# A change to a kernel

A Trainium2 kernel in raw Bass. Each change is traced through the code before it is run; then its result is given, and at the end why.

## The inputs

From the reference program:

~~~python
kernel_name = 'mk_decoder_preln_d1_seqx_r8_404d3a'
~~~

The reference program's inputs, by name, type and shape:

~~~text
x: float32 [4, 256, 256]
ctx_2048: float32 [4, 256, 256]
L0_attn_w_qkv: float32 [768, 256]
L0_attn_w_o: float32 [256, 256]
L0_ffn_w1: float32 [1024, 256]
L0_ffn_b1: float32 [1024]
L0_ffn_w2: float32 [256, 1024]
L0_ffn_b2: float32 [256]
~~~

## The kernel

This version passes the check below. Parts that the changes do not touch are left out, as marked.

~~~python
from contextlib import ExitStack
import concourse.bass as bass
from concourse import mybir
ALU = mybir.AluOpType
ACT = mybir.ActivationFunctionType
AX = mybir.AxisListType
F32 = mybir.dt.float32
F32R = mybir.dt.float32r
BF16 = mybir.dt.bfloat16
P = 128
MAXROW = 96
NEG = -1.0e30
ROUND = 12582912.0
EPS_LN = 1e-5
EPS_RMS = 1e-6
EPS_Q = 1e-5
S_RING = 2
# ... lines 18 to 20 left out
        self.u, self.kind, self.b, self.c, self.heads, self.first = u, kind, b, c, heads, first
        self.end = first + heads
def plan(B):
    units, first = [], 0
    for kind, heads in (("self", 8), ("cross", 4)):
        for b in range(B):
            for c in range(2):
                units.append(Unit(len(units), kind, b, c, heads, first))
                first += heads
    n1 = 2 * B
    dense = {u: [] for u in range(-1, len(units) + 3)}
    for b in range(1, B):
        dense[2 * b - 2].append(("qkv", b))
# ... lines 34 to 50 stand in the diff
    H2 = 8
    HD2 = S // H2
    INNER = w1.shape[0]
    C = S // P
    J = INNER // P
    SCALE1 = float(HD) ** -0.5
    SCALE2 = float(HD2) ** -0.5
    HC = H // 2
    R1, R2 = HD, HD2
    assert C == 2 and D == 2 * P and 3 * R2 == MAXROW and 3 * R1 <= MAXROW
    units, dense, stack_slot = plan(B)
    NU = len(units)
    gen_of, n = {}, 0
    def count(piece):
        nonlocal n
        for i in range(GEN_USES[piece[0]]):
            gen_of[piece + (i,)] = n
            n += 1
# ... lines 69 to 74 stand in the diff
        for piece in dense[u]:
            count(piece)
    with ExitStack() as stack:
        def sb(name, shape, dt=F32):
            return stack.enter_context(nc.sbuf_tensor(name, shape, dt))
        def sem(name):
            return stack.enter_context(nc.semaphore(name))
        ps_s = stack.enter_context(nc.psum_tensor("ps_s", [P, S_RING, 512], F32))
        ps_t = stack.enter_context(nc.psum_tensor("ps_t", [P, T_RING, 512], F32))
        ps_v = stack.enter_context(nc.psum_tensor("ps_v", [P, 512], F32))
        ps_g = stack.enter_context(nc.psum_tensor("ps_g", [P, 2, 512], F32))
# ... lines 86 to 94 stand in the diff
        wo_raw = sb("wo_raw", [P, 2, D])
        wqkv_t = sb("wqkv_t", [P, 2, 3 * D])
        wo_t = sb("wo_t", [P, 2, D])
        w_raw = sb("w_raw", [P, INNER * D // P])
        w_sign = sb("w_sign", [P, INNER * D // P], BF16)
        w1_t = sb("w1_t", [P, 2, INNER], BF16)
        w2_t = sb("w2_t", [P, J, D], BF16)
        w_abs = sb("w_abs", [P, 2])
        w_mean = sb("w_mean", [P, 2])
        b1_all = sb("b1_all", [P, INNER])
        b2_all = sb("b2_all", [P, D])
        stats = sb("stats", [P, 3, B, C, 6])
        mv = sb("mv", [P, 3, B, C, 2])
        var_e = sb("var_e", [P, 3, B, C])
        rstd = sb("rstd", [P, 3, B, C])
# ... lines 110 to 114 left out
        k_hi = sb("k_hi", [P, C, S], F32R)
        k_lo = sb("k_lo", [P, C, S], F32R)
        v_pad = sb("v_pad", [P, 2, C, H, 32])
        q_st = sb("q_st", [P, 2, HC, C, S], F32R)
        k_st = sb("k_st", [P, 2, HC, C, S], F32R)
# ... lines 120 to 126 stand in the diff
        y2_lo = sb("y2_lo", [P, C, D], F32R)
        ctx_raw = sb("ctx_raw", [P, 2, C, D])
        ctx_t = sb("ctx_t", [P, B, 2, S])
        ctx_st = sb("ctx_st", [MAXROW, H2, D])
        def cross(st, b):
            return st[:, b // 2].rearrange("p (b h) c t -> p b (h c) t", b=2)[:, b % 2]
        def cross_free(eng, b):
            eng.wait_ge(s["t_full"], units[2 * (B - 2 + b // 2) + 1].end)
        y3_q = sb("y3_q", [P, C, D], BF16)
        y3_t = sb("y3_t", [P, 2, S], BF16)
        sc = sb("sc", [P, B, 16, C])
        hid = v_pad[:].rearrange("p a c h e -> p a (c h e)")
        junk = sb("junk", [P, INNER], BF16)
        h_q = w_sign[:].rearrange("p (c i) -> p c i", c=C)
        h_m = w_raw[:, 0:INNER]
        y3 = w_raw[:, INNER:INNER + C * D].rearrange("p (c f) -> p c f", c=C)
# ... lines 143 to 157 stand in the diff
            s[name] = [sem(f"{name}{b}") for b in range(B)]
        x_in = [s[f"x_in{b}"] for b in range(B)]
        row_in = [s["row_in0"], s["row_in1"]]
        gen_full = [s["gen_full0"], s["gen_full1"]]
        gen_free = [s["gen_free0"], s["gen_free1"]]
        def gen(piece, i=0):
            k = gen_of[piece + (i,)]
            return k, ps_g[:, k % 2, :]
        def wait_gen_free(eng, k):
            if k >= 2:
                eng.wait_ge(gen_free[k % 2], k // 2)
        def wait_gen_done(eng, piece, i=0):
            k = gen_of[piece + (i,)]
            eng.wait_ge(gen_free[k % 2], k // 2 + 1)
        def wait_gen_full(eng, k):
            eng.wait_ge(gen_full[k % 2], k // 2 + 1)
# ... lines 174 to 187 left out
        l_seq = {(0, b): b + 1 for b in range(B)}
# ... lines 189 to 194 left out
        def _(sp):
            def load_ctx(b):
                if b >= 2:
                    wait_gen_done(sp, ("ctx_t", b - 2))
                sp.dma_start(ctx_raw[:, b % 2], ctx[b].rearrange("(c p) n -> p c n", p=P)).then_inc(s["ctx_in"][b], 16)
                if b >= 1:
                    sp.wait_ge(s["k2_ready"], b)
                for g in range(3):
# ... lines 203 to 208 stand in the diff
                                                       ((k_hi, k_lo, k_hi), k_st, "k_stacked"))):
                    wait_gen_done(sp, ("qkv", b), 1 + i)
                    for g, part in enumerate(parts):
                        sp.dma_start(
                            st[R1 * g:R1 * (g + 1), b % 2].bitcast(F32), part[:].bitcast(F32)
                        ).then_inc(s[done][b], 16)
            def y2_store(b):
                sp.wait_ge(s["y2_hi_ready"], b + 1)
                sp.dma_start(scratch[b, 0].rearrange("(c p) f -> p c f", p=P),
                             y2_hi[:].bitcast(F32)).then_inc(s["y2_out"][b], 16)
                sp.wait_ge(s["y2_lo_ready"], b + 1)
# ... lines 220 to 227 left out
            def max_rows(un):
                wait_gen_done(sp, ("max", un.u))
                if un.kind == "self":
                    dst = q_st[MAXROW:MAXROW + 1, un.b % 2, :, un.c, :]
                else:
                    dst = cross(q_st, un.b)[MAXROW:MAXROW + 1, 4 * un.c:4 * un.c + 4, :]
                sp.dma_start(dst.bitcast(F32), neg[0:un.heads, un.u % 2].bitcast(F32)).then_inc(row_in[un.u % 2], 16)
            sp.dma_start(xs[:, 0], x[0].rearrange("(c p) f -> p c f", p=P)).then_inc(x_in[0], 16)
            sp.dma_start(wq_raw[:], w_qkv.rearrange("(o p) f -> p o f", p=P)).then_inc(s["wqkv_in"], 16)
            for b in range(1, B):
                sp.dma_start(xs[:, b], x[b].rearrange("(c p) f -> p c f", p=P)).then_inc(x_in[b], 16)
# ... lines 239 to 245 stand in the diff
            sp.dma_start(b2_all[:], bass.AP(tensor=b2.tensor, offset=b2.offset, ap=[[0, P], [1, D]])).then_inc(s["bias_in"], 16)
            for u in range(-1, NU + 3):
                for b in stack_slot.get(u, ()):
                    y2_stack(b)
                if u + 1 < NU:
                    max_rows(units[u + 1])
# ... lines 252 to 258 stand in the diff
                    if piece == "w1_t":
                        sp.wait_ge(s["sign_done"], 1)
                        sp.dma_start(w_raw[:].rearrange("p (o f) -> p o f", o=C),
                                     w2.rearrange("(o p) f -> p o f", p=P)).then_inc(s["w2_in"], 16)
                    if piece == "ffn_down":
                        for c in range(C):
                            wait_gen_done(sp, ("ffn_down", b), C + c)
                            sp.dma_start(out[b, c * P:(c + 1) * P, :], xs[:, b, c, :]).then_inc(s["out_stored"], 16)
            sp.wait_ge(s["out_stored"], 16 * B * C)
        @block.gpsimd
        def _(pool):
            steps = [0]
            def link(ins):
                steps[0] += 1
# ... lines 273 to 311 stand in the diff
                        pool.tensor_tensor(y2_lo[:], y2[:], y2_hi[:].bitcast(F32), ALU.subtract).then_inc(s["y2_lo_ready"], 1)
# ... lines 313 to 327 stand in the diff
            def link(ins):
                steps[0] += 1
                ins.then_inc(s["act_step"], 1)
                act.wait_ge(s["act_step"], steps[0])
            def weights(w, w_in, col, t_dst):
# ... lines 333 to 335 left out
                for i in range(2):
                    k, tile = gen((w, 0), i)
                    wait_gen_full(act, k)
                    act.activation(t_dst(i), tile.bitcast(BF16).rearrange("p (j o) -> p j o", j=J),
                                   ACT.Copy).then_inc(gen_free[k % 2], 1)
            def qkv(b):
                k, tile = gen(("qkv", b), 0)
                wait_gen_full(act, k)
                act.activation(x_t[:], tile.rearrange("p (f t) -> p f t", f=2), ACT.Copy).then_inc(gen_free[k % 2], 1)
                for i, (hi, stacked, ready) in enumerate(((q_hi, "q_stacked", "q_hi_ready"), (k_hi, "k_stacked", "k_hi_ready"))):
                    k, tile = gen(("qkv", b), 1 + i)
                    wait_gen_full(act, k)
                    if b >= 1:
                        act.wait_ge(s[stacked][b - 1], 48)
                    act.activation(hi[:], tile.rearrange("p (c t) -> p c t", c=C), ACT.Copy).then_inc(s[ready], 1)
                k, tile = gen(("qkv", b), 3)
                wait_gen_full(act, k)
# ... lines 353 to 359 stand in the diff
                act.activation(dst[:, :, :, 1, HD:2 * HD], src[:, :, :, 1, :], ACT.Copy).then_inc(gen_free[k % 2], 1)
            def exps(un):
                if un.u >= 2:
                    act.wait_ge(s["pv_full"], un.u - 1)
                for i in range(un.heads):
                    t = un.first + i
                    act.wait_ge(s["t_full"], t + 1)
# ... lines 367 to 376 stand in the diff
                                   accum_out=sc[:, b, 10, c:c + 1]).then_inc(s["sq_done"], 1)
                    act.wait_ge(s["sq_done"], C * b + c + 1)
            def piece_of(piece, b):
                if piece == "qkv":
                    qkv(b)
                if piece == "wo_t":
                    k, tile = gen((piece, 0))
                    wait_gen_full(act, k)
                    act.activation(wo_t[:], tile.rearrange("p (e o) -> p e o", e=2), ACT.Copy).then_inc(gen_free[k % 2], 1)
                if piece == "w1_t":
                    weights("w1_t", "w1_in", 0, lambda i: w1_t[:, i, :].rearrange("p (j o) -> p j o", j=J))
                if piece == "w2_t":
                    weights("w2_t", "w2_in", 1, lambda i: w2_t[:, :, i * P:(i + 1) * P])
                    k, tile = gen((piece, 0), 2)
                    wait_gen_full(act, k)
                    act.activation(w_mean[:], tile[:, 0:2], ACT.Copy, scale=1.0 / (INNER * D)).then_inc(gen_free[k % 2], 1)
                if piece == "ctx_t":
# ... lines 394 to 407 stand in the diff
                        act.activation(h_t[:, c], tile.bitcast(BF16).rearrange("p (j t) -> p j t", j=J),
                                       ACT.Copy).then_inc(gen_free[k % 2], 1)
            for i in range(3):
                k, tile = gen(("wqkv_t", 0), i)
                wait_gen_full(act, k)
                src = tile.rearrange("p (f o) -> p f o", f=2)
                dst = wqkv_t[:, :, i * D:(i + 1) * D]
                if i < 2:
                    for f in range(2):
                        last = act.activation(dst[:, f].rearrange("p (c d h) -> p c h d", c=C, d=HD),
                                              src[:, f].rearrange("p (c h d) -> p c h d", c=C, d=HD), ACT.Copy)
                else:
                    last = act.activation(dst, src, ACT.Copy)
# ... lines 421 to 426 stand in the diff
                    piece_of(piece, b)
        @block.vector
        def _(dve):
            steps = [0]
            def link(ins):
# ... lines 432 to 441 stand in the diff
                dve.tensor_scalar(var_e[:, l, b, :], mv[:, l, b, :, 1], EPS_LN, None, ALU.add).then_inc(s["var_ready"], 1)
            def normalise(l, b, dst):
                dve.wait_ge(s["rstd_ready"], l_seq[(l, b)])
                for c in range(C):
                    last = dve.tensor_scalar(dst[:, c, :], xs[:, b, c, :], mv[:, l, b, c, 0:1],
                                             rstd[:, l, b, c:c + 1], ALU.subtract, ALU.mult)
                return last
            def norm1(b):
                if b >= 1:
                    wait_gen_done(dve, ("qkv", b - 1))
                normalise(0, b, y1).then_inc(s["y1_ready"], 1)
            def qkv(b):
                for i, (hi, lo, stacked, ready) in enumerate((
                        (q_hi, q_lo, "q_stacked", "q_hi_ready"),
                        (k_hi, k_lo, "k_stacked", "k_hi_ready"))):
                    k, tile = gen(("qkv", b), 1 + i)
                    wait_gen_full(dve, k)
                    dve.wait_ge(s[ready], b + 1)
                    if b >= 1:
                        dve.wait_ge(s[stacked][b - 1], 48)
                    dve.tensor_tensor(lo[:], tile.rearrange("p (c t) -> p c t", c=C), hi[:].bitcast(F32),
# ... lines 463 to 480 stand in the diff
                if un.u >= 2:
# ... lines 482 to 503 stand in the diff
                if b >= 1:
                    dve.wait_ge(s["y2_out"][b - 1], 32)
                dve.tensor_copy(y2_hi[:], y2[:]).then_inc(s["y2_hi_ready"], 1)
            def hi_context(b):
# ... lines 508 to 587 stand in the diff
                        ffn_norm(b)
                    if piece == "ffn_up":
# ... lines 590 to 597 stand in the diff
                k, tile = gen(piece, i)
                wait_gen_free(pe, k)
                if idn is identb:
                    tile = tile.bitcast(BF16)
                at = 0
                for src, rows in blocks:
                    last = pe.transpose(tile[0:rows, at:at + P], src, idn[:])
                    at += P
                last.then_inc(gen_full[k % 2], 1)
            def products(piece, i, groups):
                k, tile = gen(piece, i)
                wait_gen_free(pe, k)
                for a, e, terms in groups:
                    for j, (lhs, rhs) in enumerate(terms):
                        last = pe.matmul(tile[:, a:e], lhs, rhs, start=(j == 0), stop=(j == len(terms) - 1))
                last.then_inc(gen_full[k % 2], 1)
            def qkv(b):
                pe.wait_ge(s["y1_ready"], b + 1)
                turns(("qkv", b), 0, [(y1[:, c, f * P:(f + 1) * P], P) for f in range(2) for c in range(C)])
                wait_gen_done(pe, ("qkv", b))
# ... lines 618 to 624 left out
            def scores(un, i):
                h = un.first + i
                q, k = stack_tiles(un)[i]
                if h >= S_RING:
# ... lines 629 to 639 stand in the diff
                q, k = stack_tiles(un)[i]
                if t >= T_RING:
                    pe.wait_ge(s["exp_done"], t - T_RING + 1)
# ... lines 643 to 657 stand in the diff
                        for r in range(2):
                            for n in range(2):
                                for g in range(4):
# ... lines 661 to 665 left out
                                    last = pe.matmul(ps_v[32 * g:32 * g + 32, a:o + 256], lhs, rhs,
                                                     start=(r == 0 and n == 0), stop=(r == 1 and n == 1))
                    else:
                        for n in range(2):
                            for g in range(4):
                                at = (4 * un.c + g) * 32
                                lhs = ones[:, 0:32] if den else ctx_t[:, un.b, n, at:at + 32]
                                last = pe.matmul(ps_v[32 * g:32 * g + 32, o:o + 256], lhs,
                                                 prob(un, g)[:, n * 256:(n + 1) * 256], start=(n == 0), stop=(n == 1))
                last.then_inc(s["pv_full"], 1)
            def piece_of(piece, b):
# ... lines 677 to 686 left out
                if piece == "w2_t":
                    pe.wait_ge(s["sign_done"], 2)
                    w = w_sign[:].rearrange("p (c j q) -> p c j q", c=C, j=J)
                    for c in range(C):
                        turns((piece, 0), c, [(w[:, c, j, :], P) for j in range(J)], identb)
                    products((piece, 0), 2, [(0, 2, [(ones[:], w_abs[:])])])
                if piece == "ctx_t":
                    pe.wait_ge(s["ctx_in"][b], 16)
# ... lines 695 to 713 stand in the diff
                        pe.wait_ge(s["hq_ready"], C * b + c + 1)
                        turns((piece, b), c, [(h_q[:, c, j * P:(j + 1) * P], P) for j in range(J)], identb)
                    wait_gen_done(pe, ("w2_t", 0), 1)
# ... lines 717 to 719 left out
            pe.wait_ge(s["const_ready"], 1)
# ... lines 721 to 723 left out
            wait_gen_done(pe, ("wqkv_t", 0), 2)
            qkv(0)
            for u in range(-1, NU + 3):
                un = units[u] if 0 <= u < NU else None
                nx = units[u + 1] if u + 1 < NU else None
                if nx and nx.kind == "self" and nx.c == 0:
                    pe.wait_ge(s["q_stacked"][nx.b], 48)
                    pe.wait_ge(s["k_stacked"][nx.b], 48)
                if nx and nx.kind == "cross" and nx.c == 0:
                    pe.wait_ge(s["q2_in"][nx.b], 48)
                    pe.wait_ge(s["k2_ready"], nx.b + 1)
                if un:
                    pe.wait_ge(row_in[u % 2], 16 * (u // 2 + 1))
                for i in range(8):
                    if un and i < un.heads:
# ... lines 739 to 744 stand in the diff
                    turns(("max", nx.u), 0, [(mx[:, nx.u % 2, m * step:(m + 1) * step], step) for m in range(2)])
                for piece, b in dense[u]:
                    piece_of(piece, b)
# ... lines 748 to 750 left out
def kernel(**inputs):
# ... lines 752 to 756 left out
    for name in _INS:
        a = np.ascontiguousarray(inputs[name])
        arrays[f"in_{name}"] = a
        args.append(nc.dram_tensor(f"in_{name}", a.shape, mybir.dt.from_np(a.dtype), kind="ExternalInput").ap())
# ... lines 761 to 766 left out
~~~

## The check

Each version is built for the chip and then run in the instruction-level simulator with its race detector on. The run must end, and the outputs must be finite and agree with the reference within bounds. A version can fail by a data race, a semaphore race, a deadlock, NaN or inf, wrong values, a read of memory that it has not written, or a refusal by the build. The simulator fills memory that was never written with NaN and refuses most reads of bytes that still belong to an earlier tile.

## Change 1, to the kernel above

~~~diff
--- before.py
+++ after.py
@@ -34,17 +34,19 @@
     dense[-1].append(("wo_t", 0))
     for b in range(B):
         dense[2 * b + 3].append(("proj", b))
+        dense[2 * b + 4].append(("norm2", b))
         dense[n1 - 2 + b].append(("ctx_t", b))
-        dense[n1 + 2 * b + 2].append(("ffn_norm", b))
-        dense[n1 + 2 * b + 3].append(("ffn_up", b))
-        dense[n1 + 2 * b + 4].append(("ffn_down", b))
+    for b in range(B):
+        last = n1 + 2 * b + 1
+        dense[last + 1].append(("ffn_norm", b))
+        dense[last + 2].append(("ffn_up", b))
+        dense[last + 3].append(("ffn_down", b))
     dense[1].append(("w1_t", 0))
     dense[3].append(("w2_t", 0))
-    stack_slot = {n1 - 2 + b: [b] for b in range(B - 1)}
-    stack_slot[n1 + 2] = [B - 1]
+    stack_slot = {n1 - 2: [0], n1 - 1: [1], n1 + 1: [2], n1 + 3: [3]}
     return units, dense, stack_slot
-GEN_USES = {"wqkv_t": 3, "wo_t": 1, "ctx_t": 1, "w1_t": 2, "w2_t": 3, "qkv": 4, "proj": 1,
-            "ffn_norm": 1, "ffn_up": 4, "ffn_down": 4}
+GEN_USES = {"wqkv_t": 3, "wo_t": 1, "ctx_t": 1, "w1_t": 2, "w2_t": 3, "qkv": 4, "proj": 1, "norm2": 0,
+            "ffn_norm": 0, "ffn_up": 5, "ffn_down": 4}
 def decoder(nc, x, ctx, w_qkv, w_o, w1, b1, w2, b2, out, scratch):
     B, S, D = x.shape
     H, HD = 16, D // 16
@@ -69,6 +71,10 @@
     count(("wqkv_t", 0))
     count(("qkv", 0))
     for u in range(-1, NU + 3):
+        if 0 < u <= NU:
+            for i in range(2):
+                gen_of[("den", u - 1, i)] = n
+                n += 1
         if u + 1 < NU:
             gen_of[("max", u + 1, 0)] = n
             n += 1
@@ -86,9 +92,9 @@
         xs = sb("xs", [P, B, C, D])
         ident = sb("ident", [P, P])
         identb = sb("identb", [P, P], BF16)
-        mask_s = sb("mask_s", [P, P], BF16)
-        mask_t = sb("mask_t", [P, P], BF16)
-        half = sb("half", [P, 2])
+        identr = sb("identr", [P, P], F32R)
+        mask = sb("mask", [P, C, P], F32R)
+        expo = sb("expo", [P, 2, 2])
         ones = sb("ones", [P, P])
         pair_ones = sb("pair_ones", [P, 2, 32])
         wq_raw = sb("wq_raw", [P, 6, D])
@@ -120,7 +126,9 @@
         mx = sb("mx", [P, 2, 16])
         neg = sb("neg", [HC, 2, S], F32R)
         probs = sb("probs", [P, 2, HC * 384])
-        rec = sb("rec", [P, S])
+        summed = sb("summed", [P, 2, 512])
+        rec = sb("rec", [P, C, 8])
+        rec_rows = sb("rec_rows", [P, C, P])
         ret = sb("ret", [P, S])
         attn_t = sb("attn_t", [P, 2, C, S])
         y2_hi = sb("y2_hi", [P, C, D], F32R)
@@ -143,15 +151,15 @@
         y3_m = w_raw[:, INNER + C * D:INNER + 2 * C * D].rearrange("p (c f) -> p c f", c=C)
         h_t = sb("h_t", [P, C, J, P], BF16)
         names = """x2b_ready x_in0 x_in1 x_in2 x_in3 wqkv_in wo_in w1_in w2_in bias_in
-            const_ready const_step pads_ready
+            const_ready const_step pads0_ready pads1_ready mask_done sum_ready rec_ready
             gen_full0 gen_full1 gen_free0 gen_free1
-            s_full s_free t_full exp_done pv_full pv_free
+            s_full s_free t_full exp_done pv_full attended
               sign_done
             y1_ready  q_hi_ready  k_hi_ready  v_ready
              row_in0 row_in1
             var_ready rstd_ready y2_hi_ready y2_lo_ready k2_hi_ready k2_ready
-             scale1_in scale1_out  y3q_ready   gelu_done sq_done
-            scale2_in scale2_out hq_ready   out_stored
+             peak1_ready scale1_out  y3q_ready   gelu_done sq_done
+            peak2_ready scale2_out round2_done hq_ready   out_stored
             dve_step act_step pool_step""".split()
         s = {name: sem(name) for name in names}
         for name in ("q_stacked", "k_stacked", "ctx_in", "ctx_st_in", "y2_out", "q2_in"):
@@ -203,6 +211,8 @@
                     sp.dma_start(ctx_st[R2 * g:R2 * (g + 1)],
                                  ctx[b].rearrange("(h d) n -> d h n", d=R2)).then_inc(s["ctx_st_in"][b], 16)
             def restack(b):
+                if b == 1:
+                    sp.wait_ge(s["pads1_ready"], 2)
                 if b >= 2:
                     sp.wait_ge(s["t_full"], units[2 * (b - 2) + 1].end)
                 for i, (parts, st, done) in enumerate((((q_hi, q_hi, q_lo), q_st, "q_stacked"),
@@ -239,7 +249,7 @@
             sp.dma_start(wo_raw[:], w_o.rearrange("(o p) f -> p o f", p=P)).then_inc(s["wo_in"], 16)
             sp.dma_start(w_raw[:].rearrange("p (o f) -> p o f", o=J),
                          w1.rearrange("(o p) f -> p o f", p=P)).then_inc(s["w1_in"], 16)
-            sp.wait_ge(s["pads_ready"], 2)
+            sp.wait_ge(s["pads0_ready"], 2)
             restack(0)
             load_ctx(0)
             sp.dma_start(b1_all[:], bass.AP(tensor=b1.tensor, offset=b1.offset, ap=[[0, P], [1, INNER]])).then_inc(s["bias_in"], 16)
@@ -252,7 +262,7 @@
                 for piece, b in dense[u]:
                     if piece == "qkv":
                         restack(b)
-                    if piece == "proj":
+                    if piece == "norm2":
                         y2_store(b)
                     if piece == "ctx_t" and b + 1 < B:
                         load_ctx(b + 1)
@@ -273,39 +283,68 @@
                 ins.then_inc(s["pool_step"], 1)
                 pool.wait_ge(s["pool_step"], steps[0])
             pool.memset(ident[:], 0.0).then_inc(s["const_step"], 1)
-            pool.memset(half[:], -0.5)
-            pool.memset(mask_s[:], 0.0).then_inc(s["const_step"], 1)
-            pool.memset(mask_t[:], 0.0).then_inc(s["const_step"], 1)
+            pool.memset(expo[:, 0, :], -0.5)
+            pool.memset(expo[:, 1, :], -1.0)
             pool.memset(ones[:], 1.0)
             pool.memset(pair_ones[:], 0.0).then_inc(s["const_step"], 1)
-            pool.wait_ge(s["const_step"], 4)
+            pool.memset(h_m[:, 0:P], 0.0).then_inc(s["const_step"], 1)
+            pool.wait_ge(s["const_step"], 3)
             link(pool.affine_select(out=ident[:], in_=ident[:], compare_op=ALU.not_equal, fill=1.0, base=0,
-                               pattern=[[-1, P]], channel_multiplier=1))
+                                    pattern=[[-1, P]], channel_multiplier=1))
             pool.tensor_copy(identb[:], ident[:])
-            pool.affine_select(out=mask_s[:], in_=mask_s[:], compare_op=ALU.is_ge, fill=NEG, base=0,
-                               pattern=[[-1, P]], channel_multiplier=1)
-            pool.affine_select(out=mask_t[:], in_=mask_t[:], compare_op=ALU.is_ge, fill=NEG, base=0,
-                               pattern=[[1, P]], channel_multiplier=-1)
+            pool.tensor_copy(identr[:], ident[:])
+            for c in range(C):
+                pool.affine_select(out=mask[:, c, :], in_=h_m[:, 0:P], compare_op=ALU.is_ge, fill=NEG, base=0,
+                                   pattern=[[-1, P]], channel_multiplier=1)
             pool.memset(pair_ones[:, 0, 0:16], 1.0)
             pool.memset(pair_ones[:, 1, 16:32], 1.0).then_inc(s["const_ready"], 1)
+            link(pool.memset(k_st[:, 0].bitcast(F32), 0.0))
+            link(pool.memset(k_st[MAXROW:MAXROW + 1, 0].bitcast(F32), 1.0))
+            pool.sem_inc(s["pads0_ready"], 1)
             splits = [0]
             def lo_context(b):
                 pool.wait_ge(s["k2_hi_ready"], b + 1)
                 k2 = cross(k_st, b)[R2:2 * R2]
                 pool.wait_ge(s["y2_lo_ready"], splits[0])
+                pool.wait_ge(s["mask_done"], masks[0])
                 pool.tensor_tensor(k2, ctx_st[R2:2 * R2], k2.bitcast(F32), ALU.subtract).then_inc(s["k2_ready"], 1)
                 pool.wait_ge(s["k2_ready"], b + 1)
+            masks = [0]
+            def causal(un):
+                for i in range(0, un.heads, 2):
+                    pool.wait_ge(s["exp_done"], un.first + i + 2)
+                    p = probs[:, un.u % 2, i * 384:(i + 2) * 384].rearrange("p (h w) -> p h w", h=2)[:, :, 0:2 * P]
+                    p = p.rearrange("p h (c m) -> p h c m", c=C)
+                    pool.affine_select(out=p, in_=p, compare_op=ALU.is_ge, fill=0.0, base=0,
+                                       pattern=[[0, 2], [0, C], [1, P]], channel_multiplier=-1).then_inc(s["mask_done"], 1)
+                    masks[0] += 1
             def inverse_root(l, b):
                 pool.wait_ge(s["var_ready"], l_seq[(l, b)])
-                pool.tensor_tensor(rstd[:, l, b, :], var_e[:, l, b, :], half[:], ALU.pow).then_inc(s["rstd_ready"], 1)
+                pool.tensor_tensor(rstd[:, l, b, :], var_e[:, l, b, :], expo[:, 0, :], ALU.pow).then_inc(s["rstd_ready"], 1)
+            def quant_scale(b, peak, rms, root_dim, w, g, a):
+                v = sc[:, b]
+                link(pool.tensor_tensor(v[:, 3, :], v[:, peak, :], v[:, rms, :], ALU.mult))
+                link(pool.tensor_scalar(v[:, 4, :], v[:, 3, :], 1.0 / root_dim, EPS_Q, ALU.mult, ALU.max))
+                link(pool.tensor_tensor(v[:, 5, :], v[:, 4, :], expo[:, 1, :], ALU.pow))
+                link(pool.tensor_scalar(v[:, a, :], v[:, 4, :], w_mean[:, w:w + 1], 1.0 / 127.0, ALU.mult, ALU.mult))
+                link(pool.tensor_tensor(v[:, 3, :], v[:, 5, :], v[:, rms, :], ALU.mult))
+                return pool.tensor_scalar(v[:, g, :], v[:, 3, :], 127.0 / root_dim, None, ALU.mult)
             for b in range(B):
                 inverse_root(0, b)
+                if b == 0:
+                    link(pool.memset(k_st[:, 1].bitcast(F32), 0.0))
+                    link(pool.memset(k_st[MAXROW:MAXROW + 1, 1].bitcast(F32), 1.0))
+                    pool.sem_inc(s["pads1_ready"], 1)
             for u in range(-1, NU + 3):
+                if 0 <= u < NU and units[u].kind == "self":
+                    causal(units[u])
                 for piece, b in dense[u]:
+                    v = sc[:, b]
                     if piece == "ctx_t":
                         lo_context(b)
                     if piece == "proj":
                         inverse_root(1, b)
+                    if piece == "norm2":
                         pool.wait_ge(s["y2_hi_ready"], b + 1)
                         if b >= 1:
                             pool.wait_ge(s["y2_out"][b - 1], 32)
@@ -313,15 +352,24 @@
                         splits[0] = b + 1
                     if piece == "ffn_norm":
                         inverse_root(2, b)
-                        pool.wait_ge(s["scale1_in"], b + 1)
-                        pool.tensor_tensor(sc[:, b, 1, :], sc[:, b, 0, :], half[:], ALU.pow).then_inc(s["scale1_out"], 1)
-                        pool.wait_ge(s["bias_in"], 32)
+                        pool.wait_ge(s["rstd_ready"], l_seq[(2, b)])
+                        link(pool.tensor_tensor(v[:, 3, :], mv[:, 2, b, :, 1], rstd[:, 2, b, :], ALU.mult))
+                        link(pool.tensor_tensor(v[:, 4, :], v[:, 3, :], rstd[:, 2, b, :], ALU.mult))
+                        link(pool.tensor_scalar(v[:, 0, :], v[:, 4, :], EPS_RMS, None, ALU.add))
+                        link(pool.tensor_tensor(v[:, 1, :], v[:, 0, :], expo[:, 0, :], ALU.pow))
+                        if b == 0:
+                            wait_gen_done(pool, ("w2_t", 0), 2)
+                            pool.wait_ge(s["bias_in"], 32)
+                        pool.wait_ge(s["peak1_ready"], b + 1)
+                        quant_scale(b, 2, 1, D ** 0.5, 0, 6, 9).then_inc(s["scale1_out"], 1)
                         for c in range(C):
                             pool.tensor_tensor(xs[:, b, c, :], xs[:, b, c, :], b2_all[:], ALU.add).then_inc(s["x2b_ready"], 1)
                     if piece == "ffn_up":
-                        for c in range(C):
-                            pool.wait_ge(s["scale2_in"], C * b + c + 1)
-                            pool.tensor_tensor(sc[:, b, 8, c:c + 1], sc[:, b, 7, c:c + 1], half[:, 0:1], ALU.pow).then_inc(s["scale2_out"], 1)
+                        pool.wait_ge(s["sq_done"], C * (b + 1))
+                        link(pool.tensor_scalar(v[:, 7, :], v[:, 10, :], 1.0 / INNER, EPS_RMS, ALU.mult, ALU.add))
+                        link(pool.tensor_tensor(v[:, 8, :], v[:, 7, :], expo[:, 0, :], ALU.pow))
+                        pool.wait_ge(s["peak2_ready"], C * (b + 1))
+                        quant_scale(b, 11, 8, INNER ** 0.5, 1, 12, 13).then_inc(s["scale2_out"], 1)
         @block.scalar
         def _(act):
             steps = [0]
@@ -353,7 +401,7 @@
                 if b >= 2:
                     act.wait_ge(s["pv_full"], 2 * b - 2)
                 if b == 0:
-                    act.wait_ge(s["pads_ready"], 2)
+                    act.wait_ge(s["pads1_ready"], 1)
                 dst = v_pad[:, b % 2].rearrange("p t (g r) e -> p t g r e", r=2)
                 src = tile.rearrange("p (t g r d) -> p t g r d", t=C, r=2, d=HD)
                 act.activation(dst[:, :, :, 0, 0:HD], src[:, :, :, 0, :], ACT.Copy)
@@ -367,10 +415,15 @@
                     src = ps_t[:, t % T_RING, P:512] if un.kind == "self" else ps_t[:, t % T_RING, :]
                     act.activation(prob(un, i), src, ACT.Exp,
                                    scale=SCALE1 if un.kind == "self" else SCALE2).then_inc(s["exp_done"], 1)
+            def sums(un):
+                act.wait_ge(s["pv_full"], un.u + 1)
+                if un.u >= 2:
+                    act.wait_ge(s["attended"], un.u - 1)
+                act.activation(summed[:, un.u % 2], ps_v[:], ACT.Copy).then_inc(s["sum_ready"], 1)
             def ffn_up(b):
                 for c in range(C):
                     for i in range(2):
-                        wait_gen_done(act, ("ffn_up", b), 2 * c + i)
+                        wait_gen_done(act, ("ffn_up", b), 1 + 2 * c + i)
                     act.activation(hid[:, c, :], hid[:, c, :], ACT.Gelu).then_inc(s["gelu_done"], 1)
                     act.wait_ge(s["gelu_done"], C * b + c + 1)
                     act.activation(junk[:], hid[:, c, :], ACT.Square,
@@ -394,14 +447,17 @@
                     k, tile = gen((piece, b))
                     wait_gen_full(act, k)
                     act.activation(ctx_t[:, b], tile.rearrange("p (k t) -> p k t", k=2), ACT.Copy).then_inc(gen_free[k % 2], 1)
-                if piece == "ffn_norm":
+                if piece == "ffn_up":
                     k, tile = gen((piece, b))
                     wait_gen_full(act, k)
                     act.activation(y3_t[:], tile[:, 0:256].bitcast(BF16).rearrange("p (f t) -> p f t", f=2),
                                    ACT.Copy).then_inc(gen_free[k % 2], 1)
-                if piece == "ffn_up":
                     ffn_up(b)
                 if piece == "ffn_down":
+                    act.wait_ge(s["scale2_out"], b + 1)
+                    for c in range(C):
+                        act.activation(hid[:, c, :], hid[:, c, :], ACT.Copy, scale=sc[:, b, 12, c:c + 1],
+                                       bias=ROUND).then_inc(s["round2_done"], 1)
                     for c in range(C):
                         k, tile = gen((piece, b), c)
                         wait_gen_full(act, k)
@@ -421,6 +477,8 @@
                 last.then_inc(gen_free[k % 2], 1)
             qkv(0)
             for u in range(-1, NU + 3):
+                if 0 < u <= NU:
+                    sums(units[u - 1])
                 if 0 <= u < NU:
                     exps(units[u])
                 for piece, b in dense[u]:
@@ -432,10 +490,9 @@
                 steps[0] += 1
                 ins.then_inc(s["dve_step"], 1)
                 dve.wait_ge(s["dve_step"], steps[0])
+            def row_stats(l, b, c):
+                return dve.bn_stats(stats[:, l, b, c, :], xs[:, b, c, :])
             def variance(l, b):
-                for c in range(C):
-                    last = dve.bn_stats(stats[:, l, b, c, :], xs[:, b, c, :])
-                link(last)
                 for c in range(C):
                     last = dve.bn_aggr(mv[:, l, b, c, :], stats[:, l, b, c, :])
                 link(last)
@@ -463,18 +520,17 @@
                                       ALU.subtract).then_inc(gen_free[k % 2], 1)
                 if b + 1 < B:
                     norm1(b + 1)
-            def maxima(un):
-                for i in range(un.heads):
-                    h = un.first + i
-                    dve.wait_ge(s["s_full"], h + 1)
-                    tile = ps_s[:, h % S_RING, :]
-                    if un.kind == "self":
-                        dve.tensor_reduce(mx[:, un.u % 2, i:i + 1], tile[:, 0:P], AX.X, ALU.max)
-                        last = dve.tensor_reduce(mx[:, un.u % 2, 8 + i:9 + i], tile[:, 256:512], AX.X, ALU.max)
-                    else:
-                        last = dve.tensor_reduce(mx[:, un.u % 2, 0:8].rearrange("p (m h) -> p m h", m=2)[:, :, i],
-                                                 tile.rearrange("p (m n) -> p m n", m=2), AX.X, ALU.max)
-                    last.then_inc(s["s_free"], 1)
+            def maximum(un, i):
+                h = un.first + i
+                dve.wait_ge(s["s_full"], h + 1)
+                tile = ps_s[:, h % S_RING, :]
+                if un.kind == "self":
+                    dve.tensor_reduce(mx[:, un.u % 2, i:i + 1], tile[:, 0:P], AX.X, ALU.max)
+                    last = dve.tensor_reduce(mx[:, un.u % 2, 8 + i:9 + i], tile[:, 256:512], AX.X, ALU.max)
+                else:
+                    last = dve.tensor_reduce(mx[:, un.u % 2, 0:8].rearrange("p (m h) -> p m h", m=2)[:, :, i],
+                                             tile.rearrange("p (m n) -> p m n", m=2), AX.X, ALU.max)
+                last.then_inc(s["s_free"], 1)
             def negated(un):
                 k, tile = gen(("max", un.u))
                 wait_gen_full(dve, k)
@@ -482,22 +538,39 @@
                     dve.wait_ge(row_in[un.u % 2], 16 * (un.u // 2))
                 dve.tensor_scalar(neg[0:un.heads, un.u % 2], tile[0:un.heads, 0:256], -1.0, None,
                                   ALU.mult).then_inc(gen_free[k % 2], 1)
+            def denominators(un):
+                k, tile = gen(("den", un.u), 0)
+                wait_gen_full(dve, k)
+                step = P // un.heads
+                dve.reciprocal(rec[:, :, 0:un.heads], tile[:, 0:256].rearrange("p (c h d) -> p c h d", c=C, d=step)[:, :, :, 0]
+                               ).then_inc(gen_free[k % 2], 1)
+                wait_gen_done(dve, ("den", un.u), 0)
+                dve.tensor_copy(rec_rows[:].rearrange("p c (h d) -> p c h d", d=step),
+                                rec[:, :, 0:un.heads].unsqueeze(3).to_broadcast([P, C, un.heads, step])
+                                ).then_inc(s["rec_ready"], 1)
             def attended(un):
-                dve.wait_ge(s["pv_full"], un.u + 1)
-                link(dve.reciprocal(rec[:], ps_v[:, 256:512]))
-                if un.kind == "self":
-                    dve.tensor_tensor(attn_t[:, un.b % 2, un.c, :], ps_v[:, 0:256], rec[:], ALU.mult).then_inc(s["pv_free"], 1)
-                else:
-                    dve.tensor_tensor(ret[:], ps_v[:, 0:256], rec[:], ALU.mult).then_inc(s["pv_free"], 1)
-                    dve.wait_ge(s["pv_free"], un.u + 1)
+                k, tile = gen(("den", un.u), 1)
+                wait_gen_full(dve, k)
+                dst = attn_t[:, un.b % 2, un.c, :] if un.kind == "self" else ret[:]
+                dve.tensor_tensor(dst, tile[:, 0:256], summed[:, un.u % 2, 0:256], ALU.mult).then_inc(gen_free[k % 2], 1)
+                wait_gen_done(dve, ("den", un.u), 1)
+                if un.kind == "cross":
                     link(dve.tensor_tensor(xs[:, un.b, un.c, :], xs[:, un.b, un.c, :], ret[:], ALU.add))
+                    link(row_stats(2, un.b, un.c))
+                    if un.c == C - 1:
+                        variance(2, un.b)
+                dve.sem_inc(s["attended"], 1)
             def proj(b):
                 k, tile = gen(("proj", b))
                 wait_gen_full(dve, k)
                 dve.tensor_tensor(xs[:, b], tile.rearrange("p (c f) -> p c f", c=C), xs[:, b],
                                   ALU.add).then_inc(gen_free[k % 2], 1)
                 wait_gen_done(dve, ("proj", b))
+                for c in range(C):
+                    last = row_stats(1, b, c)
+                link(last)
                 variance(1, b)
+            def norm2(b):
                 if b >= 1:
                     dve.wait_ge(s["y2_lo_ready"], b)
                 link(normalise(1, b, y2))
@@ -508,80 +581,72 @@
                 dve.wait_ge(s["ctx_st_in"][b], 48)
                 cross_free(dve, b)
                 dve.tensor_copy(cross(k_st, b)[0:MAXROW], ctx_st[:]).then_inc(s["k2_hi_ready"], 1)
-            def quant_scale(b, cs, rms, peak, root_dim, w, g, a):
+            def ffn_norm(b):
+                link(normalise(2, b, y3))
+                dve.tensor_reduce(sc[:, b, 2, :], y3, AX.X, ALU.max, apply_absolute_value=True).then_inc(s["peak1_ready"], 1)
+            def ffn_up(b):
                 v = sc[:, b]
-                link(dve.tensor_tensor(v[:, 3, cs], v[:, peak, cs], v[:, rms, cs], ALU.mult))
-                link(dve.tensor_scalar(v[:, 4, cs], v[:, 3, cs], 1.0 / root_dim, EPS_Q, ALU.mult, ALU.max))
-                link(dve.reciprocal(v[:, 5, cs], v[:, 4, cs]))
-                link(dve.tensor_scalar(v[:, a, cs], v[:, 4, cs], w_mean[:, w:w + 1], 1.0 / 127.0, ALU.mult, ALU.mult))
-                link(dve.tensor_tensor(v[:, 3, cs], v[:, 5, cs], v[:, rms, cs], ALU.mult))
-                link(dve.tensor_scalar(v[:, g, cs], v[:, 3, cs], 127.0 / root_dim, None, ALU.mult))
-            def ffn_norm(b):
-                v = sc[:, b]
-                variance(2, b)
-                link(normalise(2, b, y3))
-                link(dve.tensor_tensor(v[:, 3, :], mv[:, 2, b, :, 1], rstd[:, 2, b, :], ALU.mult))
-                link(dve.tensor_tensor(v[:, 4, :], v[:, 3, :], rstd[:, 2, b, :], ALU.mult))
-                dve.tensor_scalar(v[:, 0, :], v[:, 4, :], EPS_RMS, None, ALU.add).then_inc(s["scale1_in"], 1)
-                link(dve.tensor_reduce(v[:, 2, :], y3, AX.X, ALU.max, apply_absolute_value=True))
                 dve.wait_ge(s["scale1_out"], b + 1)
-                if b == 0:
-                    wait_gen_done(dve, ("w2_t", 0), 2)
-                quant_scale(b, slice(0, C), 1, 2, D ** 0.5, 0, 6, 9)
                 for c in range(C):
                     last = dve.tensor_scalar(y3_m[:, c, :], y3[:, c, :], v[:, 6, c:c + 1], ROUND, ALU.mult, ALU.add)
                 link(last)
                 dve.tensor_scalar(y3_q[:], y3_m, -ROUND, None, ALU.add).then_inc(s["y3q_ready"], 1)
-            def ffn_up(b):
-                v = sc[:, b]
                 if b == 0:
                     dve.wait_ge(s["bias_in"], 32)
                 for c in range(C):
                     for i in range(2):
-                        k, tile = gen(("ffn_up", b), 2 * c + i)
+                        k, tile = gen(("ffn_up", b), 1 + 2 * c + i)
                         wait_gen_full(dve, k)
-                        dst = hid[:, c, i * 512:(i + 1) * 512]
-                        dve.scalar_tensor_tensor(out=dst, in0=tile, scalar=v[:, 9, c:c + 1],
+                        dve.scalar_tensor_tensor(out=hid[:, c, i * 512:(i + 1) * 512], in0=tile, scalar=v[:, 9, c:c + 1],
                                                  in1=b1_all[:, i * 512:(i + 1) * 512], op0=ALU.mult,
                                                  op1=ALU.add).then_inc(gen_free[k % 2], 1)
                 for c in range(C):
-                    dve.wait_ge(s["sq_done"], C * b + c + 1)
-                    dve.tensor_scalar(v[:, 7, c:c + 1], v[:, 10, c:c + 1], 1.0 / INNER, EPS_RMS,
-                                      ALU.mult, ALU.add).then_inc(s["scale2_in"], 1)
-                    link(dve.tensor_reduce(v[:, 11, c:c + 1], hid[:, c, :], AX.X, ALU.max, apply_absolute_value=True))
-                    dve.wait_ge(s["scale2_out"], C * b + c + 1)
-                    quant_scale(b, slice(c, c + 1), 8, 11, INNER ** 0.5, 1, 12, 13)
-                    link(dve.tensor_scalar(h_m, hid[:, c, :], v[:, 12, c:c + 1], ROUND, ALU.mult, ALU.add))
-                    dve.tensor_scalar(h_q[:, c, :], h_m, -ROUND, None, ALU.add).then_inc(s["hq_ready"], 1)
-                    dve.wait_ge(s["hq_ready"], C * b + c + 1)
+                    dve.wait_ge(s["gelu_done"], C * b + c + 1)
+                    dve.tensor_reduce(v[:, 11, c:c + 1], hid[:, c, :], AX.X, ALU.max,
+                                      apply_absolute_value=True).then_inc(s["peak2_ready"], 1)
             def ffn_down(b):
+                for c in range(C):
+                    dve.wait_ge(s["round2_done"], C * b + c + 1)
+                    dve.tensor_scalar(h_q[:, c, :], hid[:, c, :], -ROUND, None, ALU.add).then_inc(s["hq_ready"], 1)
                 for c in range(C):
                     k, tile = gen(("ffn_down", b), C + c)
                     wait_gen_full(dve, k)
                     dve.wait_ge(s["x2b_ready"], C * b + c + 1)
                     dve.scalar_tensor_tensor(out=xs[:, b, c, :], in0=tile[:, 0:D], scalar=sc[:, b, 13, c:c + 1],
                                              in1=xs[:, b, c, :], op0=ALU.mult, op1=ALU.add).then_inc(gen_free[k % 2], 1)
-            dve.wait_ge(x_in[0], 16)
-            variance(0, 0)
-            dve.memset(v_pad[:], 0.0)
-            dve.memset(q_st[:, 0].bitcast(F32), 0.0)
-            dve.memset(q_st[:, 1].bitcast(F32), 0.0)
+            def first_norm(b):
+                dve.wait_ge(x_in[b], 16)
+                for c in range(C):
+                    last = row_stats(0, b, c)
+                link(last)
+                variance(0, b)
+            dve.memset(q_st[:, 0].bitcast(F32), 0.0).then_inc(s["pads0_ready"], 1)
+            first_norm(0)
+            link(dve.memset(v_pad[:], 0.0))
             norm1(0)
-            link(dve.memset(k_st[:].bitcast(F32), 0.0))
-            dve.memset(k_st[MAXROW:MAXROW + 1].bitcast(F32), 1.0).then_inc(s["pads_ready"], 2)
+            dve.memset(q_st[:, 1].bitcast(F32), 0.0).then_inc(s["pads1_ready"], 1)
             for b in range(1, B):
-                dve.wait_ge(x_in[b], 16)
-                variance(0, b)
+                first_norm(b)
             qkv(0)
             for u in range(-1, NU + 3):
-                if u + 1 < NU:
-                    maxima(units[u + 1])
-                    negated(units[u + 1])
+                nx = units[u + 1] if u + 1 < NU else None
+                old = units[u - 1] if 0 < u <= NU else None
+                for i in range(8):
+                    if nx and i < nx.heads:
+                        maximum(nx, i)
+                    if old and i == 1:
+                        denominators(old)
+                    if old and i == 3:
+                        attended(old)
+                if nx:
+                    negated(nx)
                 for piece, b in dense[u]:
                     if piece == "qkv":
                         qkv(b)
                     if piece == "proj":
                         proj(b)
+                    if piece == "norm2":
+                        norm2(b)
                     if piece == "ctx_t":
                         hi_context(b)
                     if piece == "ffn_norm":
@@ -590,8 +655,6 @@
                         ffn_up(b)
                     if piece == "ffn_down":
                         ffn_down(b)
-                if 0 <= u < NU:
-                    attended(units[u])
         @block.tensor
         def _(pe):
             def turns(piece, i, blocks, idn=ident):
@@ -629,11 +692,11 @@
                     pe.wait_ge(s["s_free"], h - S_RING + 1)
                 tile = ps_s[:, h % S_RING, :]
                 for m in range(2):
-                    last = pe.matmul(tile[:, m * 256:(m + 1) * 256], q[0:MAXROW, m * P:(m + 1) * P], k[0:MAXROW, :],
-                                     start=True, stop=(un.kind == "cross"))
-                    if un.kind == "self":
-                        a = m * 256 + m * P
-                        last = pe.matmul(tile[:, a:a + P], identb[:], mask_s[:], start=False, stop=True)
+                    last = pe.matmul(tile[:, m * 256:(m + 1) * 256], q[:, m * P:(m + 1) * P], k[:, :],
+                                     start=(m == 0), stop=(un.kind == "cross" and m == 1), skip_group_check=True)
+                if un.kind == "self":
+                    diagonal = bass.AP(tensor=tile.tensor, offset=tile.offset, ap=[list(tile.ap[0]), [256 + P, 2], [1, P]])
+                    last = pe.matmul(diagonal, identr[:], mask[:], start=False, stop=True, skip_group_check=True)
                 last.then_inc(s["s_full"], 1)
             def scores_t(un, i):
                 t = un.first + i
@@ -643,15 +706,21 @@
                 tile = ps_t[:, t % T_RING, :]
                 for n in ((1, 0) if un.kind == "self" else (0, 1)):
                     a = (1 - n) * 256 if un.kind == "self" else n * 256
-                    last = pe.matmul(tile[:, a:a + 256], k[0:MAXROW + 1, n * P:(n + 1) * P], q[0:MAXROW + 1, :],
-                                     start=True, stop=(un.kind == "cross"))
-                    if un.kind == "self":
-                        last = pe.matmul(tile[:, a + n * P:a + (n + 1) * P], identb[:], mask_t[:], start=False, stop=True)
+                    last = pe.matmul(tile[:, a:a + 256], k[:, n * P:(n + 1) * P], q[:, :], start=True, stop=True)
                 last.then_inc(s["t_full"], 1)
+            def denominators(un):
+                pe.wait_ge(s["sum_ready"], un.u + 1)
+                turns(("den", un.u), 0, [(summed[:, un.u % 2, 256 + c * P:256 + (c + 1) * P], P) for c in range(C)])
+            def spread(un):
+                pe.wait_ge(s["rec_ready"], un.u + 1)
+                turns(("den", un.u), 1, [(rec_rows[:, c, :], P) for c in range(C)])
             def values(un):
-                pe.wait_ge(s["exp_done"], un.end)
+                if un.kind == "self":
+                    pe.wait_ge(s["mask_done"], (un.u + 1) * 4)
+                else:
+                    pe.wait_ge(s["exp_done"], un.end)
                 if un.u >= 1:
-                    pe.wait_ge(s["pv_free"], un.u)
+                    pe.wait_ge(s["sum_ready"], un.u)
                 for den in range(2):
                     o = 256 * den
                     if un.kind == "self":
@@ -695,19 +764,18 @@
                     turns((piece, b), 0, [(ctx_raw[:, b % 2, c, n * P:(n + 1) * P], P) for n in range(2) for c in range(C)])
                 if piece == "proj":
                     wait_gen_done(pe, ("wo_t", 0))
-                    pe.wait_ge(s["pv_free"], 2 * b + 2)
+                    pe.wait_ge(s["attended"], 2 * b + 2)
                     products((piece, b), 0, [
                         (c * D, (c + 1) * D, [(attn_t[:, b % 2, e, c * P:(c + 1) * P], wo_t[:, e, :]) for e in range(2)])
                         for c in range(C)])
-                if piece == "ffn_norm":
+                if piece == "ffn_up":
                     pe.wait_ge(s["y3q_ready"], b + 1)
                     turns((piece, b), 0, [(y3_q[:, c, f * P:(f + 1) * P], P) for f in range(2) for c in range(C)], identb)
-                if piece == "ffn_up":
-                    wait_gen_done(pe, ("ffn_norm", b))
+                    wait_gen_done(pe, ("ffn_up", b))
                     wait_gen_done(pe, ("w1_t", 0), 1)
                     for c in range(C):
                         for i in range(2):
-                            products((piece, b), 2 * c + i, [
+                            products((piece, b), 1 + 2 * c + i, [
                                 (0, 512, [(y3_t[:, f, c * P:(c + 1) * P], w1_t[:, f, i * 512:(i + 1) * 512]) for f in range(2)])])
                 if piece == "ffn_down":
                     for c in range(C):
@@ -739,6 +807,10 @@
                         scores_t(un, i)
                     if nx and i < nx.heads:
                         scores(nx, i)
+                    if 0 < u <= NU and i == 1:
+                        denominators(units[u - 1])
+                    if 0 < u <= NU and i == 3:
+                        spread(units[u - 1])
                 if nx:
                     pe.wait_ge(s["s_free"], nx.end)
                     step = nx.heads
~~~

### Trace

1. Hunks in order.
- `plan`: `norm2` split from `proj`, one slot later; ffn pieces keep their slots; `stack_slot` is a literal; `GEN_USES` gives `norm2` 0, `ffn_norm` 0, `ffn_up` 5.
- Generations: two `den` entries per unit in the two `ps_g` banks.
- Buffers: `identr`, `mask` (F32R), `expo`, `summed`, `rec`, `rec_rows`; gone are `mask_s`, `mask_t`, `half`.
- Semaphores: `pads0_ready`, `pads1_ready`, `mask_done`, `sum_ready`, `rec_ready`, `attended`, `peak1_ready`, `peak2_ready`, `round2_done`.
- SP: `restack(1)` waits for `pads1_ready` 2; the start waits for `pads0_ready` 2; `y2_store` moves to `norm2`.
- Pool: constants built through `h_m[:, 0:P]`, `k_st` pads, `causal` on `probs`, `quant_scale` on `sc`.
- Act: `sums` copies `ps_v` to `summed`; second rounding of `hid`.
- DVE: interleaved maxima, denominators, attended; pads reordered.
- PE: full-height `scores`, joined diagonal mask, `den` transposes, new waits in `values`.

2. Generation order. At u=1 the count gives den(0,0), den(0,1), max(2), then dense[1]. PE issues `denominators` at i=1, `spread` at i=3, then the max turn, then the pieces: the same order. At u=NU the count adds the last two den entries, and PE's `0 < u <= NU` covers that pass because its i loop runs to 8 regardless of `un`. `ffn_up` is transpose index 0 plus products 1..4, five uses. Numbering agrees on PE, Act and DVE.

3. Does `start=(m == 0)` lose half of a score bank? For m=0 the start clears the bits of the whole 2 KiB bank and writes columns 0..255. For m=1, start=False finds columns 256..511 clear and overwrites. The diagonal matmul then covers offsets 0 and 256+128=384, whose bits are set, so it adds. The Trainium skill's PSUM page states that a matmul without the first flag overwrites where the bit is clear and adds where it is set. The result is as intended.

4. `scores` now reads row 96, where `max_rows` puts the negated maxima. For batch 0 the row is zero from the memset and `k_st` row 96 is 1. For batch 2 the row holds batch 0's value, so every score of a query shifts by one constant; the new maximum carries the same shift, leaving a per-query factor in the exponentials that the denominator divides out. The DMA that wrote the old row was waited for through `row_in` before that unit's `scores_t`. Rows 97..127 are zero. No fault here.

5. `causal`: a self unit stores 384 columns per head. Key block 1 with queries 128..255 sits at 0..127, key block 0 with queries 0..127 at 128..255. The view takes 0:256 as two blocks of 128 and keeps m - p >= 0, the causal side. Each unit of 8 heads gives 4 increments; `values` waits for (u+1)*4, so u=0 takes 4 and u=7 takes 32. The counts match.

6. Pool's constants. The writes and reads are:
`pool.memset(h_m[:, 0:P], 0.0).then_inc(s["const_step"], 1)`
`pool.affine_select(out=mask[:, c, :], in_=h_m[:, 0:P], ...)`
`const_step` receives 3 increments (ident, pair_ones, h_m) and the wait asks for 3, so Pool's own order is sound. But `h_m = w_raw[:, 0:INNER]`, so the zeros occupy fp32 columns 0..127 of `w_raw`, on all 128 partitions. Who else writes these bytes at the start?

7. SP's opening queue: the DMA for `xs[:, 0]`, `wq_raw`, `xs[:, b]` for b=1..3, `wo_raw`, then
`sp.dma_start(w_raw[:].rearrange("p (o f) -> p o f", o=J), w1.rearrange(...)).then_inc(s["w1_in"], 16)`
and only afterwards `sp.wait_ge(s["pads0_ready"], 2)`. No wait precedes the w1 load in the printed queue. The destination is all of `w_raw`, columns 0..127 included.

8. Could something order the two accesses? Pool raises `const_ready` after the selects, and PE waits for it; SP does not before this load. Pool waits only for `const_step` and its link before the selects, never for `w1_in`. The `pads0_ready` wait would have covered it, since Pool increments that after the selects, but it stands behind the load. So the memset write and the DMA write are unordered, and so are the two select reads against the DMA. On hardware either w1 loses its first 128 columns to zeros or the mask takes weight values. The old masks were filled in place in their own buffers, so this conflict is new.

9. Pads. `pads0_ready` gets 1 from DVE after `q_st[:, 0]` and 1 from Pool after `k_st[:, 0]`; SP waits for 2. `pads1_ready` also gets one from each engine, yet Act in `qkv(0)` waits for 1. The bytes of `v_pad` are still safe: its memset is linked before `norm1(0)`, which feeds `y1_ready`, PE and Act's gen wait. The wait itself may be ambiguous and could be reported as a semaphore race, but only once Act has passed the first transposes.

10. Remaining places. `summed` has two slots, guarded by `attended` u-1. `values` waits for `sum_ready` u before rewriting `ps_v`. `rec` is read after `wait_gen_done` of den 0. `peak2_ready` and `sq_done` reach C*(b+1) before Pool's second `quant_scale`; `scale2_out` precedes Act's rounding of `hid`. No cycle shows in the printed lines.

11. Weighing. The unordered overlap on `w_raw[:, 0:128]` exists on every schedule and lies among the first instructions of Pool and SP. The `pads1_ready` wait comes later and harms no bytes. The forecast is that the race detector reports the `w_raw` conflict first.

Verdict before the run: it fails with a data race (chance of passing: 4 in 100).

### Result

The version failed with a data race.

~~~text
RaceCondition: Single-core race (core 0)
WRITE(w_raw) without proper synchronization with prior op READ(w_raw) which is Pool instruction #16, but this WRITE is only synchronized with Pool instructions through #4. The current op is SDMA packets on HWDGE queue of SP (qSPDynamicHW) engines 0,1,2,3,4,5,6,7,8,9,10,11,12,13,14,15 (#6 on engine 0).
Prior Instruction I-223 :  PL TensorScalarAffineSelect out=[dt.float32r@mask_set+128:[[256, 128], [1, 128]]] in=[R[Pool_val_-246811958_224], dt.float32@w_raw_set:[[2048, 128], [1, 128]]] base=0 pattern=[[-1, 128]] channel_multiplier=1 compare_op=AluOpType.is_ge fill_value=nan 
Current Instruction I-58 :  SP DMACopy out=[dt.float32@w_raw_set:[[2048, 128], [256, 8], [1, 256]]] in=[dt.float32@in_L0_ffn_w1_set:[[256, 128], [32768, 8], [1, 256]]] queue=qSPDynamicHW mode=Copy oob_is_err=True cce_op=AluOpType.bypass single_packet=False ant_dge_precooked=True  update:S[w1_in]+=16
~~~

## Trying a fix

Steps 6 to 8 found it: I-58 is SP's w1 load; Pool #16 (I-223) is a `mask` select reading `h_m`, while SP is ordered only through Pool #4. SP needs `const_ready`, raised behind both selects. Step 9's wait for 1 of two unordered `pads1_ready` increments must count both.

~~~diff
--- before.py
+++ after.py
@@ -248,4 +248,5 @@
                 sp.dma_start(xs[:, b], x[b].rearrange("(c p) f -> p c f", p=P)).then_inc(x_in[b], 16)
             sp.dma_start(wo_raw[:], w_o.rearrange("(o p) f -> p o f", p=P)).then_inc(s["wo_in"], 16)
+            sp.wait_ge(s["const_ready"], 1)
             sp.dma_start(w_raw[:].rearrange("p (o f) -> p o f", o=J),
                          w1.rearrange("(o p) f -> p o f", p=P)).then_inc(s["w1_in"], 16)
@@ -402,5 +403,5 @@
                     act.wait_ge(s["pv_full"], 2 * b - 2)
                 if b == 0:
-                    act.wait_ge(s["pads1_ready"], 1)
+                    act.wait_ge(s["pads1_ready"], 2)
                 dst = v_pad[:, b % 2].rearrange("p t (g r) e -> p t g r e", r=2)
                 src = tile.rearrange("p (t g r d) -> p t g r d", t=C, r=2, d=HD)
~~~

The w1 load now follows the memset and both selects, because `const_ready` is raised by a later Pool instruction. That Pool sequence waits for no DMA, so no cycle arises. Both `pads1_ready` increments come without any need of Act's `qkv(0)`, so the wait for 2 ends too. No buffer or semaphore is added. The remaining risk is a fault later in this large change that the early stop hid, perhaps against left-out lines. Chance of passing: 76 in 100.

The patched version failed with a data race.

~~~text
RaceCondition: Serialization hazard (Pool instruction with Q7 core 2 reading SBUF partitions 32-47 then Pool instruction with Q7 core 0 reading SBUF partitions 32-47): the earlier instruction is Pool instruction #68 and engine Pool is only synchronized with Pool instructions through #67 when the current instruction issues; two Q7 cores both reading, or both writing, the same 16 SBUF partitions at the same time can corrupt data and hang the Pool engine (seen on trn2 hardware). Make the Pool engine wait for the earlier instruction's completion before it issues the current one.
Earlier instruction:
I-341 :  PL TensorTensor wait:S[var_ready]>=8 out=[dt.float32@rstd_set+14:[[24, 128], [1, 2]]] in=[dt.float32@var_e_set+14:[[24, 128], [1, 2]], dt.float32@expo_set:[[4, 128], [1, 2]]] op=AluOpType.pow  update:S[rstd_ready]++1
Current instruction:
[cut]
~~~

### A second try, on top of the first

The `w_raw` race is gone; a fault that it hid now shows. Pool #68, I-341, is `inverse_root(1, 3)`: `rstd` offset 14 is (1·4+3)·2. The current instruction is cut. In pass 9 `proj` 3 precedes `ctx_t` 3, so it is `lo_context(3)`'s subtract on `R2:2 * R2`, partitions 32 to 63, where cores count from 32: core 0 takes 32-47, which core 2 serves in #68. The waits there cover only earlier splits and masks. Moving the `y2_lo` split to `norm2`, pass 10, removed the wait that covered this root. Pool must wait for `rstd_ready`; inside `inverse_root` that covers every root. In passes 6 to 8 the `mask_done` or `y2_lo_ready` waits cover the subtract, and the row 96 memsets stand behind links.

~~~diff
--- before.py
+++ after.py
@@ -323,4 +323,5 @@
                 pool.wait_ge(s["var_ready"], l_seq[(l, b)])
                 pool.tensor_tensor(rstd[:, l, b, :], var_e[:, l, b, :], expo[:, 0, :], ALU.pow).then_inc(s["rstd_ready"], 1)
+                pool.wait_ge(s["rstd_ready"], l_seq[(l, b)])
             def quant_scale(b, peak, rms, root_dim, w, g, a):
                 v = sc[:, b]
~~~

Pool now waits for #68 before the subtract, so cores 2 and 0 cannot meet on partitions 32-47. The new wait counts only Pool's own `rstd_ready` increments, with the number that `normalise` uses, so it adds no cycle and no semaphore race. Later FFN instructions start at partition 0 and share one core mapping. What remains is a fault in passes 10 and later, where the run had not yet reached, or wrong values. Chance of passing: 80 in 100.

The patched version passed the check.

The run confirms both repairs together; the patched version was not run on a chip. No run tested `act.wait_ge(s["pads1_ready"], 2)` alone, so it is not proven. The fault is cured with more order than needed: the wait in `inverse_root` holds Pool at every root, while `lo_context(3)` alone called for it. The w1 load no longer overlaps Pool's constants. "SP needs `const_ready`" is too strong: moving the load behind `pads0_ready` would also serve. That Act's wait "must count both" is too strong as well: dropping the wait would also serve, since the chain of step 9 already orders the `v_pad` memset before Act's copies. The second try rests on left-out lines: those that number layers 1 and 2 in `l_seq` are not printed, and the message shows only the 8 of root (1, 3).

## Why change 1 failed

The first rule is in the Trainium skill's architecture page: engines run in parallel, and unsynchronised access to the same memory is a real hazard. Before the change `mask_s` and `mask_t` were zeroed and filled in place, so no Pool constant shared bytes with a weight load. A chip could be harmed too: mask values taken from w1, or zeros left in w1.

The second rule concerns one engine. The Trainium skill's GPSIMD page states that consecutive Pool instructions are no barrier between Q7 cores. Cores are counted from the operand's start partition, so an operand that starts at another partition can put two cores on the same 16 partitions, and where both read or both write them, Pool must first complete the earlier instruction by a wait or an explicit drain. Before the change, the `y2_lo` split stood between `inverse_root(1, b)` and `lo_context(b)`, and its `y2_lo_ready` wait covered the root.

The trace in hindsight. The forecast was right. Steps 6 to 8 decided it. One detail in step 8 is false: "w1 loses its first 128 columns". The destination is `p (o f)` with f = 256, so the zeros could reach only columns 0..127 of w1's rows 0..127. The counts of 3 `const_step` increments, 384 for the diagonal and 32 for `mask_done` hold.

Step 9's suspicion, Act's wait for `pads1_ready` 1, got no verdict: the patched version waits for 2, and no run reported the wait for 1. The two increments are not ordered after each other, but DVE's stands before its `q_lo` subtract, whose `gen_free` increment PE awaits before the product that Act waits for ahead of `pads1_ready`, so DVE's increment has always landed by then and the suspicion does not hold by the code. Step 1 noted that `norm2` was split from `proj`, but no step followed what Pool's later split left uncovered in pass 9; step 10 looked at buffers and cycles, not at Pool's own cores.

To carry over. When a change borrows a named view as start-up scratch, resolve the view to its base buffer and check that every other access to those bytes, by a DMA or an engine, is ordered against the scratch writes and reads. When it moves a step, check which instructions relied on a wait that came with it, on Pool also those that put different Q7 cores on the same partitions.
